# A change to a kernel

A Trainium2 kernel in raw Bass. Each change is traced through the code before it is run; then its result is given, and at the end why.

## The inputs

From the reference program:

~~~python
kernel_name = 'mk_early_fusion_d2_tok_img768_r4_059a9d'
~~~

The reference program's inputs, by name, type and shape:

~~~text
x: float32 [16, 3, 128, 128]
txt: float32 [16, 32, 192]
L0_tok_patch_w: float32 [192, 3, 16, 16]
L0_tok_patch_b: float32 [192]
L0_tok_ln_g: float32 [192]
L0_tok_ln_b: float32 [192]
L0_tok_qkv_w: float32 [192, 576]
L0_tok_qkv_b: float32 [576]
L0_tok_proj_w: float32 [192, 192]
L0_tok_proj_b: float32 [192]
L0_tok_ff1_w: float32 [192, 768]
L0_tok_ff1_b: float32 [768]
L0_tok_ff2_w: float32 [768, 192]
L0_tok_ff2_b: float32 [192]
L0_attn_w_qkv: float32 [192, 576]
L0_attn_w_proj: float32 [192, 192]
L0_attn_b_proj: float32 [192]
L0_attn_temperature: float32 [12, 1, 1]
L0_ffn_W1: float32 [16, 192, 192]
L0_ffn_b1: float32 [16, 192]
L0_ffn_W2: float32 [16, 192, 192]
L0_ffn_b2: float32 [16, 192]
L0_ffn_Wg: float32 [16, 192]
L0_ffn_bg: float32 [16]
L1_attn_fc1_w: float32 [96, 192]
L1_attn_fc1_b: float32 [96]
L1_attn_convA_w: float32 [64, 96]
L1_attn_convA_b: float32 [64]
L1_attn_convB_w: float32 [96, 64]
L1_attn_convB_b: float32 [96]
L1_attn_qkv_w: float32 [288, 96]
L1_attn_qkv_b: float32 [288]
L1_attn_rpb: float32 [4, 9, 9]
L1_attn_proj_w: float32 [96, 96]
L1_attn_proj_b: float32 [96]
L1_attn_fc2_w: float32 [192, 96]
L1_attn_fc2_b: float32 [192]
L1_ffn_router_w: float32 [16, 192]
L1_ffn_router_b: float32 [16]
L1_ffn_corr_bias: float32 [16]
L1_ffn_gWg: float32 [16, 192, 96]
L1_ffn_gbg: float32 [16, 96]
L1_ffn_gWu: float32 [16, 192, 96]
L1_ffn_gbu: float32 [16, 96]
L1_ffn_gWd: float32 [16, 96, 192]
L1_ffn_gbd: float32 [16, 192]
L1_ffn_sWg: float32 [192, 192]
L1_ffn_sbg: float32 [192]
L1_ffn_sWu: float32 [192, 192]
L1_ffn_sbu: float32 [192]
L1_ffn_sWd: float32 [192, 192]
L1_ffn_sbd: float32 [192]
~~~

## The kernel

This version passes the check below. Parts that the changes do not touch are left out, as marked.

~~~python
import concourse.bass as bass
from concourse import mybir
from contextlib import ExitStack
import numpy as np
F32 = mybir.dt.float32
F32R = mybir.dt.float32r
U32 = mybir.dt.uint32
I32 = mybir.dt.int32
ALU = mybir.AluOpType
ACT = mybir.ActivationFunctionType
AX = mybir.AxisListType
ds = bass.ds
B = 16
NI, NT = 64, 32
NA = NI + NT
D = 192
# ... lines 17 to 19 left out
NH = 12
DH = D // NH
HB = NH // 4
TOK = B * NA
NTILE = TOK // 128
EARLY_TILES = 2 * NTILE // 3
E = 16
SORT_TILES = TOK // 128 + E - 1
# ... lines 28 to 30 left out
HID = 96
QR, QC = 8, 16
KR, KCOL = 10, 20
NKEY = KR * KCOL
HKEY = NKEY // 2
COLS = NA // QC
PAIRS = E // 2 + 1
# ... lines 38 to 55 left out
    def sb(self, name, shape, dt=F32):
        return self.ctx.enter_context(self.nc.sbuf_tensor(f"{self.tag}_{name}", shape, dt))
    def sem(self, name):
        return self.whole.enter_context(self.nc.semaphore(f"{self.tag}_{name}"))
def norm_stats(nc, dve, mv, st, n):
    sv = st[:, 0:6 * n].rearrange("p (n s) -> p n s", s=6)
    mean, var, dif = mv[:, 0:n], mv[:, n:2 * n], mv[:, 2 * n:3 * n]
    dve.drain()
    nc.vector.tensor_tensor(mean, sv[:, :, 1], sv[:, :, 4], ALU.add)
    nc.vector.tensor_tensor(dif, sv[:, :, 1], sv[:, :, 4], ALU.subtract)
    nc.vector.tensor_tensor(var, sv[:, :, 2], sv[:, :, 5], ALU.add)
    dve.drain()
    nc.vector.tensor_scalar(mean, mean, 0.5, None, ALU.mult)
    nc.vector.tensor_scalar(var, var, 1.0 / D, EPS, ALU.mult, ALU.add)
    nc.vector.tensor_tensor(dif, dif, dif, ALU.mult)
    dve.drain()
    return nc.vector.scalar_tensor_tensor(var, dif, 0.25, var, ALU.mult, ALU.add)
# ... lines 73 to 75 left out
def add_rows(nc, W, dve, parts, H, rows):
    for rows_in, rows_due, part in parts:
        dve.wait_ge(rows_in, rows_due)
        cols = slice(D * part.start, D * part.stop)
# ... lines 80 to 83 left out
def embed(nc, W, ps, args, x0T):
    with ExitStack() as ctx:
        S = Scope(W, ctx, "em")
# ... lines 87 to 90 left out
        st = S.sb("st", [128, 6])
        mv = [S.sb(f"mv{p}", [128, 2]) for p in range(2)]
# ... lines 93 to 95 left out
        patched, var_ready, rstd_ready, x0_ready, turned, x0T_ready, ff_loaded, ff_high = map(
# ... lines 97 to 109 left out
                W["sem"]["b"], 16)
# ... lines 111 to 113 left out
            pe.wait_ge(W["sem"]["embed"], W["count"]["embed"])
# ... lines 115 to 131 left out
        def _(pool):
            def step(s, p):
                pool.wait_ge(var_ready, s + 1)
                nc.gpsimd.tensor_tensor(rs[p][:, :], mv[p][:, 1:2], W["mhalf"][:, 0:1], ALU.pow).then_inc(rstd_ready, 1)
# ... lines 136 to 144 left out
        def _(dve):
            def step(s, p):
# ... lines 147 to 151 left out
                if within(s - 1, n):
                    q = 1 - p
                    dve.wait_ge(rstd_ready, s)
                    wait(dve, turned, s - 2)
# ... lines 156 to 163 left out
                if within(s, n):
                    nc.vector.tensor_scalar(mv[p][:, 1:2], mv[p][:, 1:2], EPS, None, ALU.add).then_inc(var_ready, 1)
                if within(s - 1, n):
                    nc.vector.tensor_tensor(x0[q][:, :], x0[q][:, :], W["lnbpe"][:, :], ALU.add).then_inc(x0_ready, 1)
            dve.wait_ge(W["sem"]["embed"], W["count"]["embed"])
# ... lines 169 to 172 left out
        def _(act):
            def step(s, p):
                act.wait_ge(turned, s + 1)
# ... lines 176 to 180 left out
            for m in SPLIT_FF:
                nc.scalar.copy(W[m + "_high"][:, :], whole[m][:, :]).then_inc(ff_high, 1)
            steady(act, step, n, 2, n)
def feed_forward(nc, W, ps, nth, xin, out, res, h96=None):
    with ExitStack() as ctx:
        S = Scope(W, ctx, f"f{nth}")
        N = B * NI // 2
        T = B * NI
# ... lines 189 to 195 left out
        def due(eng, m, value):
# ... lines 197 to 199 left out
        def _(pe):
            pe.wait_ge(W["sem"]["ff"], W["count"]["ff"])
# ... lines 202 to 229 left out
            if h96 is not None:
                for b in range(0, B, 2):
                    i = b // 2
                    due(pe, "out_ready", 2 if b < B // 2 else 4)
                    wait(pe, W["h_ready"], i - 3)
# ... lines 235 to 239 left out
                    mm.then_inc(W["h_turned"], 1)
# ... lines 241 to 245 left out
        def _(act):
            for c in range(2):
                nc.scalar.copy(by_halves(x_high[c][:, :]), x_chunk(c)).then_inc(sems["x_high"], 1)
            for i in range(2 * KC):
                c, f = i // KC, i % KC
                due(act, "hidden", i + 1)
                due(act, "g_split", i + 1 - RING)
                nc.scalar.activation(g[i % RING][:, :], ps[:, i % 4, :], ACT.Gelu_apprx_tanh,
# ... lines 254 to 259 stand in the diff
                due(dve, "x_high", c + 1)
                nc.vector.tensor_tensor(by_halves(x_low[c][:, :]), x_chunk(c), by_halves(x_high[c][:, :].bitcast(F32)),
                                        ALU.subtract).then_inc(sems["x_split"], 1)
            for i in range(2 * KC):
                c, f = i // KC, i % KC
                due(dve, "g_high", i + 1)
# ... lines 266 to 268 left out
            for c in range(2):
                for m in range(2):
                    due(dve, "summed", 2 * c + m + 1)
                    src = ps[0:HALF, 4 + 2 * c + m, :]
                    at = slice(m * T + c * N, m * T + c * N + N)
                    if res is None:
                        nc.vector.tensor_scalar(out[0:HALF, at], src, W["ff2b"][:, m:m + 1], None,
                                                ALU.add).then_inc(sems["out_ready"], 1)
                    else:
# ... lines 278 to 287 stand in the diff
    TI = B * NI
    with ExitStack() as ctx:
        S = Scope(W, ctx, tag)
        xb = [S.sb(f"xb{p}", [HALF + 1, 2 * T]) for p in range(2)]
        qs = [S.sb(f"qs{p}", [128, 2 * T]) for p in range(2)]
        ks = S.sb("ks", [HALF, 2 * T])
        kd = [S.sb(f"kd{p}", [128, NH * T]) for p in range(2)]
# ... lines 295 to 301 left out
        (xb_ready, q_done, keys_done, qkv_done, q_ready, k_ready, kd_ready, v_ready, scored, masked, shifted, exp_done, p_turned,
         pT_ready, weighed, on_ready, o_turned, oT_ready, projected, added) = map(S.sem, [
# ... lines 304 to 306 left out
        if full:
            xn_ready, x_turned, stored = map(
                S.sem, ["xn_ready", "x_turned", "stored"])
# ... lines 310 to 316 stand in the diff
        bq, bk, bo, bt = 4, 5, 6, 7
# ... lines 318 to 324 stand in the diff
            @block.sync
            def _(sp):
                def step(s, p):
                    sp.wait_ge(added, s + 1)
                    sp.dma_start(h_dram[ds(s * NA, NA), :], h96[:, ds(s * D, D)]).then_inc(stored, 16)
                steady(sp, step, B, 2, B)
# ... lines 331 to 339 stand in the diff
            def window(b, p):
                wait(pool, qkv_done, b - 1)
                for k in range(2):
                    cp = nc.gpsimd.tensor_copy(xb[p][0:HALF, T * k:T * k + T], yT[:, ds(k * TI + b * T, T)])
                cp.then_inc(xb_ready, 1)
            def spread_k(b, p):
                pool.wait_ge(k_ready, b + 1)
                nc.gpsimd.tensor_tensor(
                    kd[p][0:HALF, :].rearrange("r (g m n) -> r g m n", g=2, m=NH // 2),
                    ks[:, :].rearrange("r (g n) -> r g n", g=2)[:, :, None, :].broadcast_to([HALF, 2, NH // 2, T]),
                    W["own"][:, None, :, None].broadcast_to([HALF, 2, NH // 2, T]), ALU.mult).then_inc(kd_ready, 1)
            def step(s, p):
# ... lines 352 to 357 stand in the diff
            pe.wait_ge(ones_set, ones_due)
            pe.wait_ge(W["sem"][w], W["count"][w])
            def turn_x(b, p):
                wait(pe, k_ready, b)
                pe.wait_ge(xn_ready, b + 1)
# ... lines 363 to 366 left out
            def heads(p, at, bank):
                for g in range(2):
                    for k in range(2):
                        mm = nc.tensor.matmul(ps[0:HALF, bank, T * g:T * g + T],
                                              W["qk"][w][0:HALF + k, 2 * D * k + at + HALF * g:2 * D * k + at + HALF * (g + 1)],
# ... lines 372 to 394 left out
            def turn_p(b, p):
                pe.wait_ge(exp_done, b + 1)
                pe.wait_ge(masked, min(b + 2, n) if isinstance(b, int) else b + 2)
# ... lines 398 to 443 left out
        def _(act):
            act.wait_ge(ones_set, ones_due)
            def copy_q(b, p):
                act.wait_ge(q_done, b + 1)
                nc.scalar.copy(qs[p][0:HALF, :], ps[0:HALF, bq, 0:2 * T]).then_inc(q_ready, 1)
# ... lines 449 to 452 left out
            def copy_k(b, p):
                act.wait_ge(keys_done, b + 1)
                nc.scalar.copy(ks[:, :], ps[0:HALF, bk, 0:2 * T]).then_inc(k_ready, 1)
# ... lines 456 to 463 left out
            def copy_x(b, p):
                act.wait_ge(x_turned, b + 1)
                nc.scalar.copy(xb[p][0:HALF, :], ps[0:HALF, bk, XC:XC + 2 * T]).then_inc(xb_ready, 1)
            def copy_o(b, p):
                act.wait_ge(o_turned, b + 1)
                nc.scalar.copy(oT[0:HALF, :], ps[0:HALF, bt, 0:2 * T]).then_inc(oT_ready, 1)
            def step(s, p):
                for stage, lag in ((copy_v, 2), (copy_k, 1), (copy_q, 1), (copy_o, 4), (copy_pT, 3), (copy_x, 0),
                                   (exp, 2)):
                    if within(s - lag, n) and (full or stage is not copy_x):
                        stage(s - lag, (p + lag) % 2)
            steady(act, step, n + 4, 6, n)
        @block.vector
# ... lines 477 to 485 stand in the diff
                nc.vector.memset(qs[p][HALF:128, :], 0.0).then_inc(ones_set, 1)
            nc.vector.memset(oT[HALF:HALF + 1, :], 1.0).then_inc(ones_set, 1)
            if full:
                nc.vector.tensor_scalar(ntemp[:, :], W["temp"][:, :], -1.0, None, ALU.mult)
                dve.drain()
                for j in range(NH):
                    nc.vector.tensor_scalar(dm[:, T * j:T * j + T], W["ident"][0:T, 0:T], ntemp[:, j:j + 1], 1.0,
                                            ALU.mult, ALU.add)
                dve.wait_ge(rstd_ready, norm_due)
            def norm(b, p):
                wait(dve, x_turned, b - 1)
                nc.vector.tensor_scalar(xn[p][:, :], h96[:, ds(b * D, D)], mv[:, ds(b, 1)], rs[:, ds(b, 1)],
                                        ALU.subtract, ALU.mult).then_inc(xn_ready, 1)
            def mask(b, p):
                dve.wait_ge(scored, b + 1)
                if full:
                    nc.vector.tensor_tensor(p_[p][:, :].rearrange("t (c n) -> t c n", c=4), scores,
                                            dm[:, :].rearrange("t (c n) -> t c n", c=4), ALU.mult).then_inc(masked, 1)
# ... lines 504 to 520 left out
            def normalize(b, p):
# ... lines 522 to 525 left out
                nc.vector.tensor_tensor(on[:, :].rearrange("t (h d) -> t h d", h=NH), o[:, :, 0:DH],
                                        rec[:, :, None].broadcast_to([T, NH, DH]), ALU.mult).then_inc(on_ready, 1)
# ... lines 528 to 553 left out
def choose(nc, dve, top, at, values, n):
    for t in range(n):
        nc.vector.max(top[:, 8 * t:8 * t + 8], values[:, E * t:E * t + E])
    dve.drain()
    for t in range(n):
        nc.vector.max_index(at[:, 8 * t:8 * t + 8], top[:, 8 * t:8 * t + 8], values[:, E * t:E * t + E])
    dve.drain()
def route(nc, W, ps, H, h_dram, sorted_dram, xn_all, slot, owner):
    with ExitStack() as ctx:
        S = Scope(W, ctx, "rt")
        n = NTILE
        st, mv, rs = W["row_stats"], S.sb("mv", [128, 3 * n]), S.sb("rs", [128, n])
# ... lines 566 to 568 left out
        top, at = S.sb("top", [128, 8 * n]), S.sb("at", [128, 8 * n], U32)
# ... lines 570 to 578 left out
        before = S.sb("before", [1, SORT_TILES * E])
        ownf = S.sb("ownf", [1, SORT_TILES])
        (xn_ready, kept, turned, xT_ready, gated, oh_ready, counted,
         slot_ready, scattered, zeroed) = map(S.sem, [
             "xn_ready", "kept", "turned", "xT_ready", "gated",
             "oh_ready", "counted", "slot_ready", "scattered", "zeroed"])
        ones_set, ones_due = W["ones_set"], W["due"]("ones_set", 2)
        stat_done, rstd_ready, norm_due = W["stat_done"], W["rstd_ready"], W["due"]("norm", 1)
# ... lines 587 to 589 left out
        def _(sp):
# ... lines 591 to 593 left out
            sp.dma_start(sorted_dram.rearrange("(t p) d -> p t d", p=128),
                         W["zero"][:, None, :].broadcast_to([128, SORT_TILES, D])).then_inc(zeroed, 16)
        @block.gpsimd
        def _(pool):
            pool.wait_ge(stat_done, norm_due)
            nc.gpsimd.tensor_tensor(rs[:, :], mv[:, n:2 * n], W["mhalf"][:, 0:1].broadcast_to([128, n]),
                                    ALU.pow).then_inc(rstd_ready, 1)
            def step(s, p):
                pool.wait_ge(xn_ready, s + 1)
                nc.gpsimd.tensor_copy(xn_all[:, ds(s * D, D)], xn[p][:, :]).then_inc(kept, 1)
# ... lines 604 to 606 left out
            pool.wait_ge(kept, n)
# ... lines 608 to 613 left out
        def _(pe):
            pe.wait_ge(ones_set, ones_due)
            pe.wait_ge(W["sem"]["moe1"], W["count"]["moe1"])
            def step(s, p):
                if within(s, n):
                    pe.wait_ge(xn_ready, s + 1)
                    wait(pe, xT_ready, s - 1)
# ... lines 621 to 623 left out
                    mm.then_inc(turned, 1)
                if within(s - 1, n):
                    wait(pe, xT_ready, s)
# ... lines 627 to 629 left out
                    mm.then_inc(gated, 1)
# ... lines 631 to 635 left out
        def _(act):
            def step(s, p):
                act.wait_ge(turned, s + 1)
                wait(act, gated, s - 1)
                nc.scalar.copy(xT[p][0:HALF, :], ps[0:HALF, p, 0:256]).then_inc(xT_ready, 1)
            act.wait_ge(ones_set, ones_due)
            steady(act, step, n, 2, n)
        @block.vector
        def _(dve):
            for p in range(2):
                nc.vector.memset(xT[p][HALF:HALF + 1, :], 1.0).then_inc(ones_set, 1)
# ... lines 647 to 650 left out
            norm_stats(nc, dve, mv, st, n).then_inc(stat_done, 1)
# ... lines 652 to 654 left out
            def step(s, p):
                wait(dve, turned, s - 1)
                wait(dve, kept, s - 1)
                nc.vector.tensor_scalar(xn[p][:, :], H[:, ds(s * D, D)], mv[:, ds(s, 1)], rs[:, ds(s, 1)],
                                        ALU.subtract, ALU.mult).then_inc(xn_ready, 1)
            steady(dve, step, n, 2, n)
            dve.wait_ge(gated, n)
# ... lines 662 to 666 left out
            nc.vector.tensor_tensor(oh[:, :].rearrange("p (t e) -> p t e", t=n),
                                    W["iota"][:, None, 0:E].broadcast_to([128, n, E]),
                                    first[:, :, None].broadcast_to([128, n, E]), ALU.is_equal).then_inc(oh_ready, 1)
# ... lines 670 to 674 left out
            nc.vector.tensor_tensor(over[:, :].rearrange("p (e k) -> p e k", e=E),
                                    total[:, :, None].broadcast_to([128, E, n]),
                                    W["steps"][:, None, 0:n].broadcast_to([128, E, n]), ALU.is_gt)
            dve.drain()
            nc.vector.tensor_reduce(tiles[:, :], over[:, :].rearrange("p (e k) -> p e k", e=E), AX.X, ALU.add)
            dve.drain()
            nc.vector.tensor_copy(cnt[0][:, LEAD:], tiles[:, :])
# ... lines 682 to 705 stand in the diff
        n = SORT_TILES
        RING = 4
        xr = [S.sb(f"xr{r}", [128, D]) for r in range(RING)]
        xT = [S.sb(f"xT{p}", [HALF + 1, 256]) for p in range(2)]
# ... lines 710 to 714 left out
        (x_turned, xT_ready, up_done, g_ready, g_turned, gT_ready, down_done, y_ready) = map(S.sem, [
             "x_turned", "xT_ready", "up_done", "g_ready", "g_turned", "gT_ready", "down_done", "y_ready"])
        parts = [(S.sem("early_gathered"), 16 * EARLY_TILES, slice(0, EARLY_TILES)),
                 (S.sem("late_gathered"), 16 * (NTILE - EARLY_TILES), slice(EARLY_TILES, NTILE))]
        ones_set, ones_due = W["ones_set"], W["due"]("ones_set", 4)
# ... lines 720 to 739 left out
        def _(pe):
            pe.wait_ge(ones_set, ones_due)
            pe.wait_ge(W["sem"]["moe1"], W["count"]["moe1"])
# ... lines 743 to 746 left out
            def step(s, r):
# ... lines 748 to 758 left out
                if within(s - 1, n):
                    pe.wait_ge(xT_ready, s)
# ... lines 761 to 779 left out
        def _(act):
            act.wait_ge(ones_set, ones_due)
            def step(s, p):
                if within(s, n):
                    act.wait_ge(x_turned, s + 1)
                    nc.scalar.copy(xT[p][0:HALF, :], ps[0:HALF, p, 0:256]).then_inc(xT_ready, 1)
# ... lines 786 to 790 left out
        def _(dve):
            for x in xT + gT:
                nc.vector.memset(x[HALF:HALF + 1, :], 1.0).then_inc(ones_set, 1)
            dve.wait_ge(ones_set, ones_due)
# ... lines 795 to 814 left out
def squeeze(nc, W, ps, args, H, xsT, bias):
    with ExitStack() as ctx:
        S = Scope(W, ctx, "sq")
        n, N = NTILE, 512
        st, mv, rs = W["row_stats"], S.sb("mv", [128, 3 * n]), S.sb("rs", [128, n])
        xn = [S.sb(f"xn{p}", [128, D]) for p in range(2)]
        xnT = S.sb("xnT", [HALF, 2 * TOK])
# ... lines 822 to 825 left out
        (xn_ready, summed, turned, xnT_ready, fc_done, fc_ready, a_done, a_ready,
         b_done, b_ready) = map(S.sem, [
             "xn_ready", "summed", "turned", "xnT_ready", "fc_done", "fc_ready",
             "a_done", "a_ready", "b_done", "b_ready"])
        stat_done, rstd_ready, norm_due = W["stat_done"], W["rstd_ready"], W["due"]("norm", 1)
# ... lines 831 to 845 left out
            pool.wait_ge(W["sem"]["nat"], W["count"]["nat"])
# ... lines 847 to 857 left out
            pe.wait_ge(W["sem"]["nat"], W["count"]["nat"])
# ... lines 859 to 895 left out
            dve.wait_ge(W["sem"]["nat"], W["count"]["nat"])
# ... lines 897 to 921 left out
def neighborhood(nc, W, ps, args, xsT, bias, near_dram):
    with ExitStack() as ctx:
        S = Scope(W, ctx, "nb")
        N = 512
        qT = S.sb("qT", [128, TOK])
        kd = S.sb("kd", [128, NH2 * TOK])
# ... lines 928 to 947 left out
        ones_set, ones_due = W["ones_set"], W["due"]("ones_set", 4)
        block = ctx.enter_context(nc.Block())
        xs3 = xsT[0:HID + 1, :].rearrange("f (i j) -> f i j", i=B)
        q3 = qT[:, :].rearrange("f (i j) -> f i j", i=B)
        k4 = kd[:, :].rearrange("f (h i j) -> f h i j", h=NH2, i=B)
        scores = ps[:, 0:2, 0:2 * NKEY]
# ... lines 954 to 989 left out
        def _(pool):
            nc.gpsimd.memset(kd[:, :], 0.0).then_inc(ones_set, 1)
            pool.wait_ge(q_ready, TOK // N)
            def window(t, g):
# ... lines 994 to 1007 left out
        def _(pe):
            pe.wait_ge(W["sem"]["nat"], W["count"]["nat"])
# ... lines 1010 to 1016 left out
            pe.wait_ge(ones_set, ones_due)
# ... lines 1018 to 1057 left out
        def _(act):
# ... lines 1059 to 1061 left out
            act.wait_ge(ones_set, ones_due)
            def copy_o(t, g):
                act.wait_ge(weighed, t + 1)
                nc.scalar.copy(oT[:, :], ps[0:HID, bo, 0:128]).then_inc(oT_ready, 1)
            def copy_v(t, g):
# ... lines 1067 to 1069 left out
                for h in range(NH2):
                    at = HID * h + DH2 * h
# ... lines 1072 to 1075 left out
            def copy_pT(t, g):
                act.wait_ge(p_turned, 2 * t + 1)
                nc.scalar.copy(pT[:, 0:512], ps[0:HKEY, bt, :]).then_inc(pT_ready, 1)
# ... lines 1079 to 1088 left out
            def split_high(t, g):
                act.wait_ge(piece_loaded[g], 16 * (t - g) + 32)
                nc.scalar.copy(W["gu_high"][:, piece_columns("gu", t)], piece["gu"][g][:, :])
                nc.scalar.copy(dn_piece(t, 0), by_half(piece["dn"][g])).then_inc(high_ready, 1)
            run(act, [(copy_o, 4), (copy_v, 2), (copy_pT, 3), (bias_z, 4), (split_high, 2), (exp, 1)])
        @block.vector
        def _(dve):
            nc.vector.memset(zT[HID:HID + 1, :], 1.0).then_inc(ones_set, 1)
            for p in range(2):
                nc.vector.memset(v[p][:, :], 0.0).then_inc(ones_set, 1)
            dve.wait_ge(ones_set, ones_due)
# ... lines 1100 to 1107 left out
            def normalize(t, g):
# ... lines 1109 to 1112 left out
                nc.vector.tensor_tensor(p3, p3, rec[:, :, None].broadcast_to([128, NH2, NKEY]),
                                        ALU.mult).then_inc(p_ready, 1)
            def mask(t, g):
                dve.wait_ge(scored, t + 1)
                nc.vector.tensor_tensor(pr[g][:, :].rearrange("p (j n) -> p j n", j=2), scores,
# ... lines 1118 to 1121 left out
                wait(dve, stored[g], 8 * (t - g))
                nc.vector.tensor_copy(y[g][:, :], ps[:, by, 0:D]).then_inc(y_ready, 1)
            def biggest(t, g):
                dve.drain()
# ... lines 1126 to 1151 stand in the diff
        block = ctx.enter_context(nc.Block())
        @block.sync
        def _(sp):
            for rows_in, _, part in parts:
                sp.dma_start(add[:, :].rearrange("p (t d) -> p t d", t=n)[:, part, :],
                             near_dram.rearrange("(t p) d -> p t d", p=128)[:, part, :]).then_inc(rows_in, 16)
        @block.gpsimd
        def _(pool):
            pool.wait_ge(stat_done, norm_due)
            nc.gpsimd.tensor_tensor(rs[:, :], mv[:, n:2 * n], W["mhalf"][:, 0:1].broadcast_to([128, n]),
                                    ALU.pow).then_inc(rstd_ready, 1)
            def step(s, p):
                pool.wait_ge(xT_ready, s + 1)
                nc.gpsimd.tensor_copy(xnT[0:HALF, :].rearrange("f (k t) -> f k t", k=2)[:, :, ds(128 * s, 128)],
                                      xT[p][0:HALF, :].rearrange("f (k t) -> f k t", k=2)).then_inc(kept, 1)
            steady(pool, step, n, 2, n)
        @block.tensor
        def _(pe):
            pe.wait_ge(ones_set, ones_due)
            pe.wait_ge(W["sem"]["moe2"], W["count"]["moe2"])
            def step(s, p):
                if within(s, n):
                    pe.wait_ge(xn_ready, s + 1)
# ... lines 1175 to 1177 left out
                    mm.then_inc(turned, 1)
                if within(s - 1, n):
                    wait(pe, xT_ready, s)
# ... lines 1181 to 1183 left out
                    mm.then_inc(gated, 1)
            steady(pe, step, n + 1, 2, n)
        @block.scalar
        def _(act):
            act.wait_ge(ones_set, ones_due)
            def step(s, p):
                act.wait_ge(turned, s + 1)
                wait(act, gated, s - 1)
                wait(act, kept, s - 1)
                nc.scalar.copy(xT[p][0:HALF, :], ps[0:HALF, p, 0:256]).then_inc(xT_ready, 1)
            steady(act, step, n, 2, n)
            act.wait_ge(gated, n)
            nc.scalar.activation(sc[:, :], ps[:, 2, 0:n * E], ACT.Sigmoid).then_inc(sig_done, 1)
        @block.vector
        def _(dve):
            for p in range(2):
                nc.vector.memset(xT[p][HALF:HALF + 1, :], 1.0).then_inc(ones_set, 1)
            add_rows(nc, W, dve, parts, H, add)
            norm_stats(nc, dve, mv, st, n).then_inc(stat_done, 1)
            dve.wait_ge(rstd_ready, norm_due)
            def step(s, p):
                wait(dve, turned, s - 1)
# ... lines 1206 to 1267 stand in the diff
        WP = 4 * I2
        xb = [S.sb(f"xb{p}", [HALF + 1, 256], F32R) for p in range(2)]
        xlow = [S.sb(f"xlow{p}", [HALF + 1, 256], F32R) for p in range(2)]
        sg = [S.sb(f"sg{i}", [128, 2 * I2]) for i in range(P3)]
        hh = [S.sb(f"hh{i}", [128, 2 * (I2 + 1)]) for i in range(P3)]
# ... lines 1273 to 1278 stand in the diff
        ones_set, ones_due = W["ones_set"], W["due"]("ones_set", 4)
        block = ctx.enter_context(nc.Block())
        def out_parts(part):
            return ps[:, 6, 0:2 * D].rearrange("p (b q n) -> p b q n", q=2, n=HALF)[:, :, part, :]
# ... lines 1283 to 1285 left out
        def lagging(t, q, lag):
            if q >= lag:
                return t, q - lag
            if isinstance(t, int) and t == 0:
# ... lines 1290 to 1292 left out
        def _(sp):
            def tile(t, p):
                sp.wait_ge(y_ready, t + 1)
                sp.dma_start(out_dram[ds(128 * t, 128), :], y[p][:, :]).then_inc(stored[p], 16)
# ... lines 1297 to 1310 left out
        def _(pe):
            pe.wait_ge(ones_set, ones_due)
# ... lines 1313 to 1324 left out
            def turn(t, q):
# ... lines 1326 to 1330 left out
                mm.then_inc(turned, 1)
# ... lines 1332 to 1358 left out
        def _(act):
# ... lines 1360 to 1365 left out
            def copy_h(t, q):
                i = q % P3
                act.wait_ge(turned, PAIRS * t + q + 1)
                nc.scalar.copy(hT[i][:, :], ps[0:I2 + 1, 3 + i, 0:256]).then_inc(hT_ready, 1)
# ... lines 1370 to 1376 left out
        def _(dve):
            for p in range(2):
                for b, v in ((xb, W["ones"]), (xlow, W["zero"])):
# ... lines 1380 to 1385 stand in the diff
                nc.vector.tensor_tensor(hlow[i][:, :], ps[0:I2 + 1, 3 + i, 0:256], hT[i][:, :].bitcast(F32),
                                        ALU.subtract).then_inc(hlow_ready, 1)
            def weigh(t, q):
                i = q % P3
                dve.wait_ge(sg_ready, PAIRS * t + q + 1)
                for j in range(2):
                    o = (I2 + 1) * j
                    c = share[:, ds(t * 2 * PAIRS + 2 * q + j, 1)]
                    last = nc.vector.scalar_tensor_tensor(
                        hh[i][:, o:o + I2], sg[i][:, I2 * j:I2 * j + I2], c,
                        ps[:, i, 2 * I2 * j + I2:2 * I2 * (j + 1)], ALU.mult, ALU.mult)
                nc.vector.tensor_copy(hh[i][:, I2:2 * (I2 + 1):I2 + 1],
                                      share[:, ds(t * 2 * PAIRS + 2 * q, 2)]).then_inc(hh_ready, 1)
# ... lines 1399 to 1441 left out
def load(nc, W, args, groups, eng):
    for name, (_, _, g) in WEIGHTS.items():
        if g in groups:
            eng.dma_start(W[name][:, :], args[name]).then_inc(W["sem"][g], 16)
def build(nc, args):
    with ExitStack() as ctx:
# ... lines 1448 to 1450 left out
        W = {"nc": nc, "whole": ctx, **hold(("ident",), ctx)}
        S = Scope(W, ctx, "w")
# ... lines 1453 to 1455 left out
        W["sem"] = {g: S.sem("loaded_" + g) for g in groups if g != "ident"}
        W["count"] = {g: 16 * sum(x[2] == g for x in WEIGHTS.values()) for g in groups}
        W["count"]["b"] += 16
        W["sem"]["ident"] = W["sem"]["embed"]
        W["count"]["embed"] += W["count"]["ident"]
        ps = ctx.enter_context(nc.psum_tensor("ps", [128, 8, 512], F32))
        slot = S.sb("slot", [128, NTILE], U32)
        owner = S.sb("owner", [1, SORT_TILES], I32)
        W["row_stats"] = S.sb("row_stats", [128, 6 * NTILE])
        share = S.sb("share", [128, NTILE * 2 * PAIRS])
# ... lines 1466 to 1468 left out
        due = {"ones_set": 0, "norm": 0, "early_rows": 0, "late_rows": 0}
# ... lines 1470 to 1474 left out
        near_dram = nc.dram_tensor("near_rows", (TOK, D), F32, kind="Internal").ap()
        sorted_dram = nc.dram_tensor("sorted_rows", (SORT_TILES * 128, D), F32, kind="Internal").ap()
        done_dram = nc.dram_tensor("done_rows", (SORT_TILES * 128, D), F32, kind="Internal").ap()
        H = S.sb("H", [128, NTILE * D])
# ... lines 1479 to 1482 left out
        for m, w in SPLIT_FF.items():
            for part in ("_high", "_low"):
                W[m + part] = early.enter_context(nc.sbuf_tensor("w_" + m + part, list(w), F32R))
        W["ff_sems"] = {m: S.sem("ff_" + m) for m in FF_COUNTS}
        for m in ("h_turned", "h_ready"):
            W[m] = S.sem(m)
        for m in ("qk", "v", "proj"):
            W[m] = {w: W[f"{m}_{w}"] for w in "ab"}
# ... lines 1491 to 1496 stand in the diff
                with ExitStack() as start:
                    W.update(hold(("embed",), start))
                    W["lnbpe"] = Scope(W, start, "w").sb("lnbpe", [128, D])
                    with nc.Block() as block:
                        @block.sync
                        def _(sp):
                            load(nc, W, args, ("ident", "embed"), sp)
# ... lines 1504 to 1507 left out
                    embed(nc, W, ps, args, x0T)
# ... lines 1509 to 1512 left out
        with middle:
            M = Scope(W, middle, "m")
            xn_all = M.sb("xn_all", [128, NTILE * D])
            route(nc, W, ps, H, h_dram, sorted_dram, xn_all, slot, owner)
            experts_one(nc, W, ps, H, sorted_dram, done_dram, xn_all, slot, owner)
# ... lines 1518 to 1521 left out
        with ExitStack() as mid:
            M = Scope(W, mid, "s")
            xsT = M.sb("xsT", [HID + 1, TOK])
            bias = [[M.sb(f"bias{c}{g}", [128, NH2 * NKEY]) for g in range(2)] for c in range(3)]
# ... lines 1526 to 1533 stand in the diff
        o = np.zeros((HALF + 1, 2, w.shape[1]), f)
        o[:HALF] = w.reshape(2, HALF, -1).transpose(1, 0, 2)
        if bias is not None:
# ... lines 1537 to 1540 left out
    def rows(v, p=128):
        return np.broadcast_to(v, (p, v.shape[-1]))
# ... lines 1543 to 1618 left out
def kernel(**inputs):
# ... lines 1620 to 1623 left out
    args = {k: nc.dram_tensor("in_" + k, v.shape, F32, kind="ExternalInput").ap() for k, v in arrays.items()}
    args["out"] = nc.dram_tensor("out_rows", (TOK, D), F32, kind="ExternalOutput").ap()
# ... lines 1626 to 1628 left out
~~~

## The check

Each version is built for the chip and then run in the instruction-level simulator with its race detector on. The run must end, and the outputs must be finite and agree with the reference within bounds. A version can fail by a data race, a semaphore race, a deadlock, NaN or inf, wrong values, a read of memory that it has not written, or a refusal by the build. The simulator fills memory that was never written with NaN and refuses most reads of bytes that still belong to an earlier tile.

## Change 1, to the kernel above

~~~diff
--- before.py
+++ after.py
@@ -254,6 +254,11 @@
                                      bias=W["ff1b"][:, f:f + 1]).then_inc(sems["gelu_done"], 1)
                 due(act, "gelu_done", i + 1)
                 nc.scalar.copy(g_high[c][:, f * N:f * N + N], g[i % RING][:, :]).then_inc(sems["g_high"], 1)
+            if h96 is not None:
+                for i in range(B // 2):
+                    act.wait_ge(W["h_turned"], i + 1)
+                    nc.scalar.copy(h96[0:NI, 2 * D * i:2 * D * i + 2 * D],
+                                   ps[0:NI, i % 4, 0:2 * D]).then_inc(W["h_ready"], 1)
         @block.vector
         def _(dve):
             for c in range(2):
@@ -278,10 +283,11 @@
                         nc.vector.scalar_tensor_tensor(out[0:HALF, at], src, W["ff2b"][:, m:m + 1],
                                                        res[0:HALF, at], ALU.add, ALU.add).then_inc(sems["out_ready"], 1)
             if h96 is not None:
+                dve.wait_ge(W["sem"]["b"], W["count"]["b"])
                 for i in range(B // 2):
-                    dve.wait_ge(W["h_turned"], i + 1)
-                    nc.vector.tensor_copy(h96[0:NI, 2 * D * i:2 * D * i + 2 * D],
-                                          ps[0:NI, i % 4, 0:2 * D]).then_inc(W["h_ready"], 1)
+                    dve.wait_ge(W["h_ready"], i + 1)
+                    for b in (2 * i, 2 * i + 1):
+                        nc.vector.bn_stats(W["h_stats"][:, 6 * b:6 * b + 6], h96[:, b * D:b * D + D])
 def attention(nc, W, ps, tag, T, w, yT, x0T, x1T, h96, h_dram):
     full = h96 is not None
     n = B if full else B * NI // T
@@ -310,7 +316,6 @@
             dm = S.sb("dm", [T, NH * T])
             ntemp = S.sb("ntemp", [T, NH])
             xn = [S.sb(f"xn{p}", [T, D]) for p in range(2)]
-            st = S.sb("st", [T, 6 * B])
             mv = S.sb("mv", [T, 3 * B])
             rs = S.sb("rs", [T, B])
         scores = ps[0:T, 0:4, 0:HB * T]
@@ -318,7 +323,7 @@
         RC = 2 * T
         XC = 2 * NA
         VC = 2 * T
-        ones_set, ones_due = W["ones_set"], W["due"]("ones_set", 9)
+        ones_set, ones_due = W["ones_set"], W["due"]("ones_set", 7)
         stat_done, rstd_ready, norm_due = W["stat_done"], W["rstd_ready"], W["due"]("norm", int(full))
         block = ctx.enter_context(nc.Block())
         if full:
@@ -331,9 +336,12 @@
                 sp.wait_ge(stored, 16 * B)
         @block.gpsimd
         def _(pool):
-            for p in range(2):
-                nc.gpsimd.memset(kd[p][:, :], 0.0).then_inc(ones_set, 1)
+            def clear(p):
+                nc.gpsimd.memset(kd[p][:, :], 0.0)
+                pool.drain()
             if full:
+                for p in range(2):
+                    clear(p)
                 pool.wait_ge(stat_done, norm_due)
                 nc.gpsimd.tensor_tensor(rs[:, :], mv[:, B:2 * B], W["mhalf"][0:T, 0:1].broadcast_to([T, B]),
                                         ALU.pow).then_inc(rstd_ready, 1)
@@ -352,6 +360,8 @@
                 for stage, lag in ((window, 0), (spread_k, 1)):
                     if within(s - lag, n) and (not full or stage is not window):
                         stage(s - lag, (p + lag) % 2)
+                        if stage is window and isinstance(s, int) and s < 2:
+                            clear(s)
             steady(pool, step, n + 1, 4, n)
         @block.tensor
         def _(pe):
@@ -477,9 +487,7 @@
         def _(dve):
             dve.wait_ge(W["sem"][w], W["count"][w])
             if full:
-                for b in range(B):
-                    nc.vector.bn_stats(st[:, 6 * b:6 * b + 6], h96[:, b * D:b * D + D])
-                norm_stats(nc, dve, mv, st, B).then_inc(stat_done, 1)
+                norm_stats(nc, dve, mv, W["h_stats"], B).then_inc(stat_done, 1)
             for p in range(2):
                 nc.vector.memset(xb[p][HALF:HALF + 1, :], 1.0).then_inc(ones_set, 1)
                 nc.vector.memset(v[p][:, :], 1.0).then_inc(ones_set, 1)
@@ -682,24 +690,26 @@
             dve.drain()
             ends = prefix_sum(nc, dve, cnt, LEAD, E, 1)[:, LEAD:]
             nc.vector.tensor_tensor(base[:, :], ends, tiles[:, :], ALU.subtract)
-            nc.vector.tensor_tensor(before[:, :].rearrange("p (j e) -> p j e", j=SORT_TILES),
-                                    ends[0:1, None, :].broadcast_to([1, SORT_TILES, E]),
-                                    W["iota"][0:1, 0:SORT_TILES, None].broadcast_to([1, SORT_TILES, E]), ALU.is_le)
             nc.vector.tensor_tensor(rank[:, :], ps[:, 3, 0:n * E], c[:, (LEAD - 1) * E:(LEAD + n - 1) * E], ALU.add)
             dve.drain()
             nc.vector.tensor_scalar(base[:, :], base[:, :], 128.0, None, ALU.mult)
-            nc.vector.tensor_reduce(ownf[:, :], before[:, :].rearrange("p (j e) -> p j e", j=SORT_TILES), AX.X,
-                                    ALU.add)
             dve.drain()
             r3 = rank[:, :].rearrange("p (t e) -> p t e", t=n)
             nc.vector.tensor_tensor(r3, r3, base[:, None, :].broadcast_to([128, n, E]), ALU.add)
-            nc.vector.tensor_scalar(owner[:, :], ownf[:, :], float(E - 1), float(2 * D), ALU.min, ALU.mult)
             dve.drain()
             nc.vector.tensor_tensor(rank[:, :], rank[:, :], oh[:, :], ALU.mult)
             dve.drain()
             nc.vector.tensor_reduce(posf[:, :], r3, AX.X, ALU.add)
             dve.drain()
             nc.vector.tensor_copy(slot[:, :], posf[:, :]).then_inc(slot_ready, 1)
+            nc.vector.tensor_tensor(before[:, :].rearrange("p (j e) -> p j e", j=SORT_TILES),
+                                    ends[0:1, None, :].broadcast_to([1, SORT_TILES, E]),
+                                    W["iota"][0:1, 0:SORT_TILES, None].broadcast_to([1, SORT_TILES, E]), ALU.is_le)
+            dve.drain()
+            nc.vector.tensor_reduce(ownf[:, :], before[:, :].rearrange("p (j e) -> p j e", j=SORT_TILES), AX.X,
+                                    ALU.add)
+            dve.drain()
+            nc.vector.tensor_scalar(owner[:, :], ownf[:, :], float(E - 1), float(2 * D), ALU.min, ALU.mult)
 def experts_one(nc, W, ps, H, sorted_dram, done_dram, xn_all, slot, owner):
     with ExitStack() as ctx:
         S = Scope(W, ctx, "e1")
@@ -1126,26 +1136,16 @@
                 nc.vector.tensor_reduce(nmax[g][:, :], pr[g][:, :].rearrange("p (h n) -> p h n", h=NH2), AX.X,
                                         ALU.max, negate=True).then_inc(shifted, 1)
             run(dve, [(copy_pT, 3), (normalize, 2), (mask, 1), (biggest, 1), (copy_y, 4)])
-def route_four(nc, W, ps, H, near_dram, xnT, share):
+def route_four(nc, W, ps, H, near_dram, xnT, sc, sig_done):
     with ExitStack() as ctx:
         S = Scope(W, ctx, "rf")
-        n, G = NTILE, 4
+        n = NTILE
         add = S.sb("add", [128, n * D])
         st, mv, rs = W["row_stats"], S.sb("mv", [128, 3 * n]), S.sb("rs", [128, n])
         xn = [S.sb(f"xn{p}", [128, D]) for p in range(2)]
         xT = [S.sb(f"xT{p}", [HALF + 1, 256]) for p in range(2)]
-        sc, sfc = S.sb("sc", [128, n * E]), S.sb("sfc", [128, n * E])
-        pair = S.sb("pair", [128, n * G * 6])
-        gs = S.sb("gs", [128, n * G])
-        ge, gt = S.sb("ge", [128, n * G * G]), S.sb("gt", [128, n * G * G])
-        gm = S.sb("gm", [128, n * G])
-        top, at = S.sb("top", [128, 8 * n]), S.sb("at", [128, 8 * n], U32)
-        atf = S.sb("atf", [128, 8 * n])
-        hit = S.sb("hit", [128, n * 4 * E])
-        sel = S.sb("sel", [128, n * E])
-        tot = S.sb("tot", [128, n])
-        (xn_ready, turned, xT_ready, gated, kept, sig_done) = map(S.sem, [
-            "xn_ready", "turned", "xT_ready", "gated", "kept", "sig_done"])
+        (xn_ready, turned, xT_ready, gated, kept) = map(S.sem, [
+            "xn_ready", "turned", "xT_ready", "gated", "kept"])
         parts = row_parts(W)
         ones_set, ones_due = W["ones_set"], W["due"]("ones_set", 2)
         stat_done, rstd_ready, norm_due = W["stat_done"], W["rstd_ready"], W["due"]("norm", 1)
@@ -1206,62 +1206,73 @@
                 nc.vector.tensor_scalar(xn[p][:, :], H[:, ds(s * D, D)], mv[:, ds(s, 1)], rs[:, ds(s, 1)],
                                         ALU.subtract, ALU.mult).then_inc(xn_ready, 1)
             steady(dve, step, n, 2, n)
-            dve.wait_ge(sig_done, 1)
-            dve.wait_ge(W["sem"]["moe2"], W["count"]["moe2"])
-            t3 = lambda x: x[:, :].rearrange("p (t e) -> p t e", t=n)
-            nc.vector.tensor_tensor(t3(sfc), t3(sc), W["corr"][:, None, :].broadcast_to([128, n, E]), ALU.add)
-            dve.drain()
-            s4 = sfc[:, :].rearrange("p (g e) -> p g e", e=4)
-            p6 = pair[:, :].rearrange("p (g e) -> p g e", e=6)
-            nc.vector.tensor_tensor(p6[:, :, 0:3], s4[:, :, 0:3], s4[:, :, 1:4], ALU.add)
-            nc.vector.tensor_tensor(p6[:, :, 3:5], s4[:, :, 0:2], s4[:, :, 2:4], ALU.add)
-            nc.vector.tensor_tensor(p6[:, :, 5:6], s4[:, :, 0:1], s4[:, :, 3:4], ALU.add)
-            dve.drain()
-            nc.vector.tensor_reduce(gs[:, :], p6, AX.X, ALU.max)
-            dve.drain()
-            mine = gs[:, :].rearrange("p (t g) -> p t g", g=G)[:, :, :, None].broadcast_to([128, n, G, G])
-            other = gs[:, :].rearrange("p (t g) -> p t g", g=G)[:, :, None, :].broadcast_to([128, n, G, G])
-            q4 = lambda x: x[:, :].rearrange("p (t g h) -> p t g h", g=G, h=G)
-            q3 = lambda x: x[:, :].rearrange("p (t g) -> p t g", g=G * G)
-            nc.vector.tensor_tensor(q4(ge), other, mine, ALU.is_ge)
-            nc.vector.tensor_tensor(q4(gt), other, mine, ALU.is_gt)
-            dve.drain()
-            nc.vector.tensor_tensor(q3(ge), q3(ge), W["earlier"][:, None, :].broadcast_to([128, n, G * G]), ALU.mult)
-            nc.vector.tensor_tensor(q3(gt), q3(gt), W["later"][:, None, :].broadcast_to([128, n, G * G]), ALU.mult)
-            dve.drain()
-            nc.vector.tensor_tensor(ge[:, :], ge[:, :], gt[:, :], ALU.add)
-            dve.drain()
-            nc.vector.tensor_reduce(gm[:, :], ge[:, :].rearrange("p (g h) -> p g h", h=G), AX.X, ALU.add)
-            dve.drain()
-            nc.vector.tensor_scalar(gm[:, :], gm[:, :], 1.5, None, ALU.is_lt)
-            dve.drain()
-            nc.vector.tensor_tensor(s4, s4, gm[:, :, None].broadcast_to([128, n * G, 4]), ALU.mult)
-            dve.drain()
-            choose(nc, dve, top, at, sfc, n)
-            nc.vector.tensor_copy(atf[:, :], at[:, :])
-            dve.drain()
-            h4 = hit[:, :].rearrange("p (t k e) -> p t k e", t=n, k=4)
-            nc.vector.tensor_tensor(
-                h4, W["iota"][:, None, None, 0:E].broadcast_to([128, n, 4, E]),
-                atf[:, :].rearrange("p (t k) -> p t k", t=n)[:, :, 0:4, None].broadcast_to([128, n, 4, E]),
-                ALU.is_equal)
-            dve.drain()
-            nc.vector.tensor_reduce(t3(sel), hit[:, :].rearrange("p (t k e) -> p t e k", t=n, k=4), AX.X, ALU.add)
-            dve.drain()
-            nc.vector.tensor_tensor(sel[:, :], sel[:, :], sc[:, :], ALU.mult)
-            dve.drain()
-            nc.vector.tensor_reduce(tot[:, :], t3(sel), AX.X, ALU.add)
-            dve.drain()
-            nc.vector.tensor_scalar(tot[:, :], tot[:, :], 1e-20, None, ALU.add)
-            dve.drain()
-            nc.vector.reciprocal(tot[:, :], tot[:, :])
-            dve.drain()
-            nc.vector.tensor_tensor(t3(sel), t3(sel), tot[:, :, None].broadcast_to([128, n, E]), ALU.mult)
-            dve.drain()
-            s18 = share[:, :].rearrange("p (t e) -> p t e", t=n)
-            nc.vector.tensor_scalar(s18[:, :, 0:E], t3(sel), 2.5, None, ALU.mult)
-            nc.vector.memset(s18[:, :, E:E + 2], 1.0)
-def experts_four(nc, W, ps, H, xnT, share, out_dram):
+def share_buffers(S):
+    n, G, bufs = NTILE, 4, {}
+    for name, cols in (("sfc", n * E), ("pair", n * G * 6), ("gs", n * G), ("ge", n * G * G), ("gt", n * G * G),
+                       ("gm", n * G), ("top", 8 * n), ("atf", 8 * n), ("hit", n * 4 * E), ("sel", n * E), ("tot", n)):
+        bufs[name] = S.sb(name, [128, cols])
+    bufs["at"] = S.sb("at", [128, 8 * n], U32)
+    return bufs
+def expert_shares(nc, W, dve, bufs, sc, sig_done, share):
+    n, G = NTILE, 4
+    sfc, pair, gs, ge, gt, gm, top, at, atf, hit, sel, tot = (
+        bufs[m] for m in ("sfc", "pair", "gs", "ge", "gt", "gm", "top", "at", "atf", "hit", "sel", "tot"))
+    dve.wait_ge(sig_done, 1)
+    dve.wait_ge(W["sem"]["moe2"], W["count"]["moe2"])
+    t3 = lambda x: x[:, :].rearrange("p (t e) -> p t e", t=n)
+    nc.vector.tensor_tensor(t3(sfc), t3(sc), W["corr"][:, None, :].broadcast_to([128, n, E]), ALU.add)
+    dve.drain()
+    s4 = sfc[:, :].rearrange("p (g e) -> p g e", e=4)
+    p6 = pair[:, :].rearrange("p (g e) -> p g e", e=6)
+    nc.vector.tensor_tensor(p6[:, :, 0:3], s4[:, :, 0:3], s4[:, :, 1:4], ALU.add)
+    nc.vector.tensor_tensor(p6[:, :, 3:5], s4[:, :, 0:2], s4[:, :, 2:4], ALU.add)
+    nc.vector.tensor_tensor(p6[:, :, 5:6], s4[:, :, 0:1], s4[:, :, 3:4], ALU.add)
+    dve.drain()
+    nc.vector.tensor_reduce(gs[:, :], p6, AX.X, ALU.max)
+    dve.drain()
+    mine = gs[:, :].rearrange("p (t g) -> p t g", g=G)[:, :, :, None].broadcast_to([128, n, G, G])
+    other = gs[:, :].rearrange("p (t g) -> p t g", g=G)[:, :, None, :].broadcast_to([128, n, G, G])
+    q4 = lambda x: x[:, :].rearrange("p (t g h) -> p t g h", g=G, h=G)
+    q3 = lambda x: x[:, :].rearrange("p (t g) -> p t g", g=G * G)
+    nc.vector.tensor_tensor(q4(ge), other, mine, ALU.is_ge)
+    nc.vector.tensor_tensor(q4(gt), other, mine, ALU.is_gt)
+    dve.drain()
+    nc.vector.tensor_tensor(q3(ge), q3(ge), W["earlier"][:, None, :].broadcast_to([128, n, G * G]), ALU.mult)
+    nc.vector.tensor_tensor(q3(gt), q3(gt), W["later"][:, None, :].broadcast_to([128, n, G * G]), ALU.mult)
+    dve.drain()
+    nc.vector.tensor_tensor(ge[:, :], ge[:, :], gt[:, :], ALU.add)
+    dve.drain()
+    nc.vector.tensor_reduce(gm[:, :], ge[:, :].rearrange("p (g h) -> p g h", h=G), AX.X, ALU.add)
+    dve.drain()
+    nc.vector.tensor_scalar(gm[:, :], gm[:, :], 1.5, None, ALU.is_lt)
+    dve.drain()
+    nc.vector.tensor_tensor(s4, s4, gm[:, :, None].broadcast_to([128, n * G, 4]), ALU.mult)
+    dve.drain()
+    choose(nc, dve, top, at, sfc, n)
+    nc.vector.tensor_copy(atf[:, :], at[:, :])
+    dve.drain()
+    h4 = hit[:, :].rearrange("p (t k e) -> p t k e", t=n, k=4)
+    nc.vector.tensor_tensor(
+        h4, W["iota"][:, None, None, 0:E].broadcast_to([128, n, 4, E]),
+        atf[:, :].rearrange("p (t k) -> p t k", t=n)[:, :, 0:4, None].broadcast_to([128, n, 4, E]),
+        ALU.is_equal)
+    dve.drain()
+    nc.vector.tensor_reduce(t3(sel), hit[:, :].rearrange("p (t k e) -> p t e k", t=n, k=4), AX.X, ALU.add)
+    dve.drain()
+    nc.vector.tensor_tensor(sel[:, :], sel[:, :], sc[:, :], ALU.mult)
+    dve.drain()
+    nc.vector.tensor_reduce(tot[:, :], t3(sel), AX.X, ALU.add)
+    dve.drain()
+    nc.vector.tensor_scalar(tot[:, :], tot[:, :], 1e-20, None, ALU.add)
+    dve.drain()
+    nc.vector.reciprocal(tot[:, :], tot[:, :])
+    dve.drain()
+    nc.vector.tensor_tensor(t3(sel), t3(sel), tot[:, :, None].broadcast_to([128, n, E]), ALU.mult)
+    dve.drain()
+    s18 = share[:, :].rearrange("p (t e) -> p t e", t=n)
+    nc.vector.tensor_scalar(s18[:, :, 0:E], t3(sel), 2.5, None, ALU.mult)
+    nc.vector.memset(s18[:, :, E:E + 2], 1.0)
+def experts_four(nc, W, ps, H, xnT, sc, sig_done, share, out_dram):
     with ExitStack() as ctx:
         S = Scope(W, ctx, "e4")
         n, P3 = NTILE, 3
@@ -1273,6 +1284,7 @@
         hT = [S.sb(f"hT{i}", [I2 + 1, 256], F32R) for i in range(P3)]
         hlow = [S.sb(f"hlow{i}", [I2 + 1, 256], F32R) for i in range(P3)]
         y = [S.sb(f"y{p}", [128, D]) for p in range(2)]
+        share_bufs = share_buffers(S)
         stored = [S.sem(f"stored{p}") for p in range(2)]
         (xb_ready, up_done, sg_ready, hh_ready, turned, hT_ready, hlow_ready, summed, y_ready) = map(S.sem, [
             "xb_ready", "up_done", "sg_ready", "hh_ready", "turned", "hT_ready", "hlow_ready", "summed", "y_ready"])
@@ -1380,6 +1392,8 @@
                     nc.vector.tensor_copy(b[p][HALF:HALF + 1, :].rearrange("f (k t) -> f k t", k=2),
                                           v[HALF:HALF + 1, None, 0:128].broadcast_to([1, 2, 128])
                                           ).then_inc(ones_set, 1)
+            expert_shares(nc, W, dve, share_bufs, sc, sig_done, share)
+            dve.drain()
             def split_h(t, q):
                 i = q % P3
                 dve.wait_ge(hT_ready, PAIRS * t + q + 1)
@@ -1491,6 +1505,7 @@
         with early:
             E1 = Scope(W, early, "h")
             h96 = W["h96"] = E1.sb("h96", [NA, B * D])
+            W["h_stats"] = E1.sb("h_stats", [NA, 6 * B])
             with ExitStack() as first:
                 A = Scope(W, first, "x")
                 x0T, x1T, yT = (A.sb(m, [HALF, 2 * B * NI]) for m in ("x0T", "x1T", "yT"))
@@ -1526,8 +1541,9 @@
             squeeze(nc, W, ps, args, H, xsT, bias)
             neighborhood(nc, W, ps, args, xsT, bias, near_dram)
         xnT = S.sb("xnT", [HALF, 2 * TOK])
-        route_four(nc, W, ps, H, near_dram, xnT, share)
-        experts_four(nc, W, ps, H, xnT, share, args["out"])
+        scores, scores_ready = S.sb("scores", [128, NTILE * E]), S.sem("scores_ready")
+        route_four(nc, W, ps, H, near_dram, xnT, scores, scores_ready)
+        experts_four(nc, W, ps, H, xnT, scores, scores_ready, share, args["out"])
 def laid_out(i):
     f = np.float32
     def halves(w, bias=None):
~~~

### Trace

1. The hunks in order.
 a. `feed_forward`: the copy of `ps[0:NI, i % 4, 0:2*D]` to `h96` moves from DVE to ACT. DVE gets a wait on `W["sem"]["b"]`, waits on `h_ready`, and runs `bn_stats` into `W["h_stats"]`.
 b. `attention`: `st` goes, the `ones_set` due drops from 9 to 7, and the `kd` memsets lose their increments and become `clear(p)` with `pool.drain()`. The non-full case calls it inside `step`. `norm_stats` reads `W["h_stats"]`.
 c. `route`: the `before`/`ownf`/`owner` chain moves behind `slot`.
 d. `route_four`: `sc` and `sig_done` become arguments, and the share arithmetic moves to `expert_shares`, run by DVE in `experts_four` with buffers from `share_buffers`.
 e. `build`: allocates `h_stats`, `scores` and `scores_ready`.

2. Does the ACT copy read a bank that is ready, and does PE reuse it safely? ACT waits `h_turned >= i + 1`, then copies bank `i % 4` and increments `h_ready`. PE does `wait(pe, W["h_ready"], i - 3)`.
 - For i=0 to 3 that wait is at or below 0, and banks 0 to 3 are filled.
 - At i=4 PE needs `h_ready` 1, so ACT has finished bank 0.
 - At i=7 PE needs 4, so bank 3 is free.
While ACT reads bank i % 4, PE may write only the other three. ACT's earlier gelu reads of banks 0 to 3 precede the copies on ACT itself. PE's side of those banks is untouched. ScalarE may read PSUM and write SBUF, so the operand is legal.

3. Can the new waits form a cycle? PE waits `out_ready` 2 or 4. DVE issues those increments in its summed loop, ahead of the new `wait_ge` on `b`, so PE cannot be held by that wait. ACT needs only `h_turned`, from PE. DVE needs `h_ready`, from ACT. The chain runs DVE to PE to ACT to DVE, and PE's return wait on `h_ready` asks only for ACT's earlier copies. The loads of group `b` are issued in lines left out. The increment beside `W["sem"]["b"], 16)` inside `embed` belongs to an earlier phase, and `load` also counts on that semaphore. No printed line puts a `b` load after this block.

4. Does `bn_stats` read written bytes? It reads `h96[:, b*D : b*D+D]`, all 96 partitions. Rows 0 to 63 for b = 2i, 2i+1 are columns 2Di to 2Di+2D, exactly what copy i writes (i=0: 0 to 383; i=7: 2688 to 3071). `h_ready >= i + 1` comes from ACT alone, in order. Rows 64 to 95 appear to come from the DMA counted by `W["count"]["b"] += 16`; the wait demands the full total, so no partial count passes. `h_stats` is `[NA, 96]`, written at 6b to 6b+6, last 90 to 96. Every column exists before `norm_stats`, which opens with `dve.drain()`. VectorE work needs such a separation: the Trainium skill's VectorE page warns that same-engine read-after-write is unsafe without one. The drain supplies it, and a Block end lies between.

5. Do the `ones_set` counts agree? Remaining increments: `xb` two, `v` two, `qs` two, `oT` one, making 7. The two Pool ones are gone, and the due is 7. No other engine increments in that block on printed lines.

6. With `ones_set` no longer covering `kd`, who orders the memset before its readers? Non-full: `step` takes window, then spread_k at lag 1.
 - s=0: `window(0)`, `clear(0)`, drain.
 - s=1: `window(1)`, `clear(1)`, drain, then `spread_k(0)` writes `kd[0]`.
 - s=2: `window(2)`, `spread_k(1)` writes `kd[1]`.
 - s=3 onward: no clear, so no live slot is erased.
 `steady(pool, step, n + 1, 4, n)` peels enough steps for s=0 and 1 to be plain integers; the body's own `within(s - lag, n)` and `isinstance` tests need that. Readers come behind `kd_ready`, raised by `spread_k`, which Pool issues after the drain. Rows 96 to 127, touched only by the memset, are therefore complete as well. Per-core skew on GpSimd is the hazard the Trainium skill's GPSIMD page raises; here memset and multiply both start at partition 0, with a drain between. In the full case both clears precede the `stat_done` wait and every `spread_k`. PE's own `kd_ready` wait is in lines left out.

7. Is the delayed window a deadlock? Pool issues `window(0)` first, so `xb_ready` rises earlier than before. PE waits for `ones_set`, which DVE raises without Pool in the non-full case. In the full case DVE's `rstd_ready` wait needs Pool, Pool needs `stat_done`, and DVE raises that first. Nothing circular.

8. `route`: is `ends` still intact when `before` reads it late? `ends` is a view of the prefix result; the intervening writes go to `base`, `rank`, `posf` and `slot`, none of them `cnt`. `before`, drain, `ownf`, drain, `owner`: each read follows a drain. `slot` is unchanged: base times 128, drain, add, drain, multiply, drain, reduce, drain, copy. The removed operations each shared a drain that remains. `owner` is now the last DVE instruction, with neither increment nor drain. Its consumers are in `experts_one`, another Block. The existing code passes `yT` from DVE's final `out_ready` writes to Pool's `window`, which has no wait on them, across such a boundary; the Block end carries that order, so it carries `owner` too.

9. `sc` and `sig_done`: ACT in `route_four` writes all 192 columns, then increments `scores_ready`. `expert_shares` waits for 1, then for `moe2`. The semaphore and tensor live in `S`, outside both functions, so the bytes survive. The names `scores` and `scores_ready` are not otherwise printed under that scope.

10. `expert_shares`: the body is the old one with buffers renamed; every intermediate has its drain, and all twelve names are unpacked in the order listed, with `at` U32. `choose` fills `top` and `at` for 12 tiles. DVE runs it after its `ones_set` increments, so PE and ACT start without it, and before `split_h` and `weigh`. The `dve.drain()` after the call separates the `share` writes from `weigh`. Printed readers of `share` are both in `weigh`, on DVE. Pool's lines 1297 to 1310 are left out.

11. Space: `experts_four` gains sfc 768, pair 1152, gs 192, ge 768, gt 768, gm 192, top 384, atf 384, hit 3072, sel 768, tot 48, at 384, together 8880 bytes per partition; `scores` adds 768. `h_stats` replaces `st` at 384. The whole total cannot be formed from printed lines; `neighborhood`, with `kd` of NH2 × 6144 bytes plus six biases, is a likelier peak than `experts_four`.

12. Weighing: no count, order or index fails on the printed lines. The riskiest new access is `bn_stats` over `h96`, written by ACT and a DMA; `dve.wait_ge(W["h_ready"], i + 1)` with the wait on the full `b` count closes it. The memset of `kd` closes by `pool.drain()` ahead of `kd_ready`. What stays open is the SBUF total and the unseen issue of the `b` loads. The forecast is that it passes.

Verdict before the run: it passes the check (chance of passing: 80 in 100).

### Result

The version passed the check.

## Why change 1 passed

A near version failed with a data race:

~~~text
RaceCondition: Single-core race (core 0)
WRITE(aa_kd0) without proper synchronization with prior op WRITE(aa_kd0) which is Pool instruction #31, but this WRITE is only synchronized with Pool instructions through #30.
Prior Instruction I-740 :  PL Memset out=[dt.float32@aa_kd0_set:[[1536, 128], [1, 1536]]] mode=Const constant=0 
Current Instruction I-745 :  PL TensorTensor wait:S[aa_k_ready]>=1 out=[dt.float32@aa_kd0_set:[[1536, 96], [1, 1536]]] in=[dt.float32@aa_ks_set:[[256, 96], [128, 2], [0, 6], [1, 128]], dt.float32@w_own_set:[[6, 96], [0, 2], [1, 6], [0, 128]]] op=AluOpType.mult  update:S[aa_kd_ready]++1
~~~

From that version to this one:

~~~diff
--- before.py
+++ after.py
@@ -339,4 +339,5 @@
             def clear(p):
                 nc.gpsimd.memset(kd[p][:, :], 0.0)
+                pool.drain()
             if full:
                 for p in range(2):
~~~

The easiest place to break is `clear(p)` in the non-full attention. Before the change each `kd` memset raised `ones_set`. ACT waits `ones_set` before `copy_k` raises `k_ready`, and `spread_k` waits on `k_ready`, so the memset was ordered before Pool's multiply. The change removes those increments and lowers the due from 9 to 7, so that chain no longer covers `kd`. Only `pool.drain()` after the memset replaces it.

The near version lacks that line. Its message names I-740, the memset of `aa_kd0` (128 partitions), and I-745, a TensorTensor waiting `aa_k_ready >= 1`: `spread_k(0)`, which writes 96 partitions of the same buffer. The wait orders Pool only through instruction #30, while the memset is #31. The row length of 1536 is NH times T with T = 128, so this is the non-full call.

The deciding rule comes from the message: two Pool writes in program order still need synchronization. The GPSIMD skill page states a narrower hazard, a read of partitions that a different core wrote. Here both operands start at partition 0, so each core rewrites its own rows. That a chip would be harmed without the drain is not run and looks doubtful.

The trace in hindsight. The forecast was right. Step 6 decided it: it found that `ones_set` no longer covers `kd`, ran s=0 to 3, and closed on the drain ahead of `spread_k`. Step 12 ranks `bn_stats` as the riskiest access and puts `kd` second, although `kd` is where the near version broke. Recounted and correct: due 7, 8880 bytes, `h_stats` 384, `scores` 768. Steps resting on left-out lines include 2 (the banks PE's transposes write), 3 (`b` loads), 4 (rows 64 to 95), 6 (`steady`, PE's `kd_ready` wait), 8 (`prefix_sum`, and that `yT` comes from `out_ready` writes), 10 (Pool lines), 11 (total). The pass settles the SBUF total and, in the simulator, the `b` loads and the late read of `ends`.

To carry over. When a memset's semaphore increment is dropped, trace which later instruction on the same engine was ordered by it through other engines, and check that a drain, or a wait that covers the memset itself, now stands between the two writes.
